# A change to a kernel

A Trainium2 kernel in raw Bass. Each change is traced through the code before it is run; then its result is given, and at the end why.

## The inputs

From the reference program:

~~~python
kernel_name = 'mk_conv_preact_d2_conv_nhwc256_51bfb6'
~~~

The reference program's inputs, by name, type and shape:

~~~text
x: float32 [2, 128, 256, 256]
L0_conv_w_in: float32 [768, 256]
L0_conv_b_in: float32 [768]
L0_conv_w_out: float32 [256, 256]
L0_conv_b_out: float32 [256]
L1_conv_w_f1: float32 [128, 128]
L1_conv_b_f1: float32 [128]
L1_conv_w_f2: float32 [64, 128]
L1_conv_b_f2: float32 [64]
L1_conv_w_v: float32 [128, 128]
L1_conv_b_v: float32 [128]
~~~

## The kernel

This version passes the check below. Parts that the changes do not touch are left out, as marked.

~~~python
import numpy as np
import concourse.bass as bass
from concourse import mybir
from contextlib import ExitStack
def preact_attention_warp_kernel(nc, x, w_in_t, b_in_cols, b_in_v, w_out_t, b_out_rows,
                                 w_f1_t, b_f1_col, w_f2_t, b_f2_rows, w_v_t, b_v_rows,
                                 grid_rows, unit_shift, row_pick, head_rows, half_sign, cell_bias, out):
    f32 = mybir.dt.float32
    i32 = mybir.dt.int32
    ALU = mybir.AluOpType
    ACT = mybir.ActivationFunctionType
    X = mybir.AxisListType.X
    ds = bass.ds
    B, T, F, C = x.shape
    P = 128
    NF, NC_ = F // P, C // P
    HEADS, BAND = 4, 16
    D = C // HEADS
    SCALE = float(D) ** -0.5
    WIN = P + 2 * BAND
    WLO = [0, F - WIN]
    MASKED = -1e30
    GROUPS, EPS = 32, 1e-5
    GS = C // GROUPS
    H, W = F, C
    WH = 32
    CI = T // WH
    ENTRY = 4 * CI
    WW = 26
    NG = WH - WW
    ROWS = T * F // P
    SR = 16
    SCH = ROWS // SR
    TR = 4
    TCH = H // TR
    UR, UC = 16, 32
    BR = P // UC
    UB = UR // BR
    TX = W // UC
    UNITS = (H // UR) * TX
    QR, QT = 20, 19
    XW, XM, YM = 64, 16, 17
    HR = QR + 2 * UR - BR
    YT = QT + HR + 1
    PENALTY = 66.0
    STEPS_U = WW // 2
    HALF = STEPS_U // 2
    LEAD, SLOTS = 3, 4
    SPOT = 128
    assert WW % 2 == 0 and QR * CI <= SPOT
    XE, YE = W + XW, H + YT
    VR = 32
    JG = VR // (2 * TR)
    NGR = TCH // (2 * JG)
    NGH = UB * NG
    NFB = WW * 2
    PAIRS = UNITS // 2
    x1 = nc.dram_tensor("x1_scratch", [B, T, F, C], f32).ap()
    tables = [nc.dram_tensor(f"neighbour_table_{b}", [H * W * NG, ENTRY], f32).ap() for b in range(B)]
    windows = [nc.dram_tensor(f"window_table_{b}", [WW, XE, YE * CI], f32).ap() for b in range(B)]
    bf16 = mybir.dt.bfloat16
    ctx = ExitStack()
    with ctx:
        def sb(name, shape, dt=f32):
            return ctx.enter_context(nc.sbuf_tensor(name, shape, dt))
        def sem(name):
            return ctx.enter_context(nc.semaphore(name))
# ... lines 68 to 71 left out
                def take(shape):
                    n = int(np.prod(shape[1:]))
                    at[0] += n
                    assert at[0] <= words, (name, at[0])
                    flat = space[:, at[0] - n:at[0]]
                    names = "abcde"[:len(shape) - 1]
                    if len(names) == 1:
                        return flat
                    return flat.rearrange(f"p ({' '.join(names)}) -> p {' '.join(names)}",
                                          **dict(zip(names, shape[1:])))
# ... lines 82 to 84 left out
        stats_space, rows_space, att_space, vrows_space, warp_space = (space(at) for at in (0, 0, 11264, 9216, 0))
# ... lines 86 to 95 left out
        bv = sb("bv", [P, T])
        ident = sb("ident", [P, P])
        averager = sb("averager", [P, P])
        mask = sb("mask", [P, 2, WIN])
        grid = sb("grid", [P, UR * UC])
        shift = sb("shift", [P, UNITS])
# ... lines 102 to 121 left out
        g_rstd = sb("g_rstd", [P, GROUPS])
        diag = sb("diag", [P, NC_, P])
        mean_c = [sb(f"mean_c{k}", [P, C]) for k in range(2)]
        rstd_c = [sb(f"rstd_c{k}", [P, C]) for k in range(2)]
        att_scale = sb("att_scale", [P, B, NC_])
        att_shift = sb("att_shift", [P, B, NC_])
        x_in = att_space([P, 2, NF, C])
        xn = att_space([P, NC_, F])
        qk = att_space([P, 4, F])
        v = att_space([P, 2, NF, C])
        sm = att_space([P, HEADS, 2, WIN])
        nmax = sb("nmax", [P, HEADS, 2])
        ex = att_space([P, HEADS, 2, WIN])
        esum = sb("esum", [P, HEADS, 2])
        rsum = sb("rsum", [P, HEADS, 2])
        PSTEP = F + WLO[1]
        prob = sb("prob", [P, HEADS, 2 * PSTEP])
        pt = att_space([P, HEADS, 2, F])
        att_t = att_space([P, NC_, F])
        x_bo = att_space([P, 2, NF, C])
        x1_out = att_space([P, 2, NF, C])
        t_in = rows_space([P, 2, TR, W])
        t_u = rows_space([P, 2, TR, W + 1])
        t_in0 = sb("t_in0", [P, W])
        t_u0 = sb("t_u0", [P, W + 1])
        entries = sb("entries", [P, TR, 2, NG * ENTRY])
        vrows = vrows_space([P, 2, 2, WW, VR, CI])
        w_in = sb("w_in", [P, 4, UR, UC])
        w_u = sb("w_u", [P, UR, UC])
        hmid = sb("hmid", [P, UB * P])
        mean_hmid = sb("mean_hmid", [P, 1])
        mean_rep = sb("mean_rep", [P, P])
        centre = sb("centre", [P, WH, 2])
# ... lines 155 to 175 left out
        SHP = [P, UB, 2, NG]
# ... lines 177 to 192 left out
        FB = [P, 2, WW]
# ... lines 194 to 203 left out
        pair_bank = [ctx.enter_context(nc.psum_tensor(f"banks{k}", [P, 2, 512], f32)) for k in (0, 2, 4)]
        bank = [pair_bank[k // 2][:, k % 2, :] for k in range(6)]
        bank += [ctx.enter_context(nc.psum_tensor(f"bank{k}", [P, 512], f32)) for k in (6, 7)]
        consts_loaded = sem("consts_loaded")
        consts_built = sem("consts_built")
        N_LOADED, N_BUILT = 17 * 16, 4
# ... lines 210 to 291 left out
        CENTRE_LINKS = 22
        CENTRE_MAX = 2.0 ** 20
        HIDDEN_AT, FLOW_AT, TRANSPOSES_AT, TURN_AT, COUNT_AT = 2, 3, 4, 6, STEPS_U - 1
        RELU_AT, HATS_AT = 3, STEPS_U - 2
        FINISH_AT = 7
        PREP_QUOTA = (2, 0, 0, 0, 1, 2, 2, 1, 3, 2, 3, 2, 2) + (0,) * (STEPS_U - 13)
        COMBINE_QUOTA = (1, 2, 2) + (0,) * (STEPS_U - 3)
        AGAIN = -(-YT // VR)
        PEEL = AGAIN + AGAIN % 2
        AGAINS = [-(-AGAIN // 2), AGAIN // 2]
        N_VSTORES = [3 * (H // VR // 2) + 3 * n for n in AGAINS]
        ATT_LINKS, TABLE_LINKS, PREP_LINKS, STATS_LINKS = 8, 2, 22, (9, 5)
        REFETCH_LINKS = 38 * UB
        def scores_of(h, w):
            z = h // 2 * 2 + w
            k, at = (3 + h % 2, z * WIN) if z < 3 else (5, h % 2 * WIN)
            return bank[k][:, at:at + WIN]
        def wait(eng, s, value):
            if not (isinstance(value, int) and value <= 0):
                eng.wait_ge(s, value)
        class Chain:
            def __init__(self, eng, s, base):
                self.eng, self.s, self.base, self.n = eng, s, base, 0
            def link(self, ins):
                self.n += 1
                ins.then_inc(self.s, 1)
                self.eng.wait_ge(self.s, self.base + self.n)
            def later(self, ins):
                self.n += 1
                ins.then_inc(self.s, 1)
                yield
                self.eng.wait_ge(self.s, self.base + self.n)
            def mark(self, ins):
                self.n += 1
                ins.then_inc(self.s, 1)
            def settle(self):
                yield
                self.eng.wait_ge(self.s, self.base + self.n)
        class Steps(Chain):
            def __init__(self, eng, s, base, begun):
                Chain.__init__(self, eng, s, base)
                self.begun = begun
            def link(self, ins):
                Chain.link(self, ins)
                self.eng.sem_inc(self.begun, 1)
        def schedule(eng, stats_body, stats_end, front, step, att_loads, table_begin, table_chunk,
                     table_end, warp_begin, warp_unit, warp_end):
            for b in range(B):
# ... lines 340 to 355 left out
                def group(g, par):
                    for j in range(JG):
                        table_chunk(b, g, par, j, 0), table_chunk(b, g, par, j, 1)
# ... lines 359 to 365 left out
                warp_begin(b)
                def warp_pairs(first, last=False):
                    for par in (0, 1):
                        for k in (0, 1):
                            warp_unit(b, first + par, par, k, last=last and par == 1 and k == 1)
# ... lines 371 to 375 left out
        def tile_at(pair, k):
            return 2 * (pair // TX) + k, pair % TX
        def after(pair, par, k):
            return (pair, par, 1) if k == 0 else (pair + 1, 1 - par, 0)
        def ahead(pair, par, k):
            return (pair, par, 0) if k else (pair - 1, 1 - par, 1)
        def begins(pair, k):
            return isinstance(pair, int) and pair == 0 and k == 0
        def step_at(par, k, i):
            return (2 * par + k) * STEPS_U + i
        def hats_of(par, k, i):
            return hx[:, step_at(par, k, i) % SLOTS]
        def window_bank(par, k, i):
            return pair_bank[1 + step_at(par, k, i) % 2]
        HY_PARTS = ((0, HALF), (HALF, STEPS_U))
        def hats_y(k, part):
            lo, hi = HY_PARTS[part]
            return hy[:, k, lo * 2 * UB:hi * 2 * UB, :]
        def stats_source(s):
            src = (x if s % 2 == 0 else x1)[s // 2]
            return src.rearrange("t f c -> (t f) c").rearrange("(p r) c -> p r c", p=P)
        block = ctx.enter_context(nc.Block())
        @block.sync
        def _(sp):
            for dst, src in ((win, w_in_t.rearrange("(k p) o -> p k o", p=P)),
# ... lines 401 to 404 left out
                             (halves_of, half_sign), (cell, cell_bias)):
                sp.dma_start(dst.ap(), src).then_inc(consts_loaded, 16)
            def stats_body(s, i):
                src = stats_source(s)
                if s % 2 and isinstance(i, int) and i == 0:
                    for k in range(2):
                        sp.wait_ge(x1_stored[k], 16 * (T // 2) * (s // 2 + 1))
                for k in range(2):
                    wait(sp, rows_read, s * SCH + 2 * i + k - 1)
                    sp.dma_start(rows_in[:, k], src[:, ds((2 * i + k) * SR, SR), :]).then_inc(rows_loaded[k], 16)
            def load_x(b, t, k):
                sp.dma_start(x_in[:, k], x[b, t].rearrange("(q p) c -> p q c", p=P)).then_inc(x_loaded[k], 16)
            def att_loads(b):
                wait(sp, x_bo_ready, b * T)
                wait(sp, xt_done, b * T)
                load_x(b, 0, 0)
                load_x(b, 1, 1)
            def load_next(b, t, k):
                sp.wait_ge(x_bo_ready, b * T + t - 1)
                sp.wait_ge(xt_done, b * T + t - 1)
                load_x(b, t, k)
            def front(b, pair, k):
                load_next(b, 2, 0)
            def store_x1(b, t, k):
                sp.wait_ge(x1_ready, b * T + t + 1)
                sp.dma_start(x1[b, t].rearrange("(q p) c -> p q c", p=P), x1_out[:, k]).then_inc(x1_stored[k], 16)
            def step(b, pair, k, last=False):
                t = 2 * pair + k
                if not (isinstance(t, int) and t == 0):
                    store_x1(b, t - 1, 1 - k)
                if not (isinstance(t, int) and t + 3 >= T):
                    load_next(b, t + 3, 1 - k)
                if last:
                    store_x1(b, t, k)
            def load_t(b, c, k):
                sp.dma_start(t_in[:, k], x1[b, :, ds(c * TR, TR), :]).then_inc(t_loaded[k], 16)
            def table_begin(b):
                for k in range(2):
                    sp.wait_ge(x1_stored[k], 16 * (T // 2) * (b + 1))
                sp.wait_ge(rows_read, (2 * b + 2) * SCH)
                if b:
                    sp.wait_ge(t_u_ready, b * TCH)
                    sp.wait_ge(t_u0_ready, b)
                sp.dma_start(t_in0[:, :], x1[b, :, 0, :]).then_inc(t0_loaded, 16)
                load_t(b, 0, 0)
                load_t(b, 1, 1)
            def table_chunk(b, group, par, j, k):
                pair = JG * group + j
                c = 2 * pair + k
                if not (isinstance(c, int) and c + 2 >= TCH):
                    sp.wait_ge(t_u_ready, b * TCH + c + 1)
                    load_t(b, c + 2, k)
                if j == JG - 1 and k:
                    store_windows(b, group, par)
            def store_windows(b, group, par):
                sp.wait_ge(vrows_ready, (b * (H // VR) + group + 1) * VR)
                for x0, q, np_ in ((0, 0, P), (P, 1, P), (W, 0, XW)):
                    for below in (0, H):
                        if below and not (isinstance(group, int) and group * VR < YT):
                            continue
                        rows = min(VR, YT - group * VR) if below else VR
                        dst = windows[b].rearrange("h x y -> x h y")[x0:x0 + np_, :, ds((group * VR + below) * CI, rows * CI)]
                        sp.dma_start(dst, vrows[0:np_, par, q].rearrange("p h y c -> p h (y c)")[:, :, 0:rows * CI]
                                     ).then_inc(vrows_stored[par], 16)
            def load_w(b, pair, par, k):
                ty, tx = tile_at(pair, k)
                sp.dma_start(w_in[:, 2 * par + k], x1[b, :, ds(ty * UR, UR), ds(tx * UC, UC)]
                             ).then_inc(w_loaded[2 * par + k], 16)
            def load_windows(b, pair, par, heads):
                cells = windows[b].rearrange("h x e -> (h x e)")
                last = ((WW - 1) * XE + W - 1) * YE * CI + (H - 1) * CI
                for h in heads:
                    _, at = nc.values_load_multi_w_load_instructions(window_at[0:1, par, h:h + 2], engines=[sp.engine],
                                                                     min_val=0, max_val=last)
                    for j in range(2):
                        span = cells[ds(at[j], ((XW - 1) * YE + QT + HR) * CI)]
                        both = bass.AP(span.tensor, span.offset, [[QT * CI, 2], [YE * CI, XW], [1, HR * CI]])
                        sp.dma_start(win_v[:, par, h + j, :], both).then_inc(v_loaded[par], 16)
            def store_tile(b, pair, k):
                ty, tx = tile_at(pair, k)
                sp.wait_ge(y_ready, b * UNITS + 2 * pair + k + 1)
                sp.dma_start(out[b, :, ds(ty * UR, UR), ds(tx * UC, UC)],
                             y_out[:, k].rearrange("p (r c) -> p r c", c=UC)).then_inc(y_stored[k], 16)
            def warp_begin(b):
                load_w(b, 0, 0, 0)
                load_w(b, 0, 0, 1)
                for k in range(2):
                    sp.wait_ge(vrows_stored[k], 16 * (b + 1) * N_VSTORES[k])
                sp.wait_ge(offsets_ready, b * PAIRS + 1)
                sp.sem_inc(windows_begun, 1)
                load_windows(b, 0, 0, range(0, WW, 2))
            def warp_unit(b, pair, par, k, last=False):
                more = not (isinstance(pair, int) and pair + 1 >= PAIRS)
                if more:
# ... lines 499 to 508 left out
            def warp_end(b):
                store_tile(b, PAIRS - 1, 1)
            def nothing(*a, **k):
                pass
# ... lines 513 to 517 left out
            for k in range(TR):
                sp.wait_ge(table_stored[k], 16 * (H // TR) * B)
        @block.gpsimd
        def _(pool):
            chain = Chain(pool, pool_chain, 0)
            chain.link(pool.memset(ident[:, :], 0.0))
            pool.affine_select(out=ident[:, :], in_=ident[:, :], compare_op=ALU.not_equal, fill=1.0,
                               base=0, pattern=[[-1, P]], channel_multiplier=1).then_inc(consts_built, 1)
            pool.memset(averager[:, :], 1.0 / P)
            chain.link(pool.memset(mask[:, :, :], 0.0))
            for k in range(2):
                for sign in (1, -1):
                    chain.link(pool.affine_select(out=mask[:, k, :], in_=mask[:, k, :], compare_op=ALU.is_ge,
                                                  fill=MASKED, base=BAND + sign * (k * P - WLO[k]),
                                                  pattern=[[-sign, WIN]], channel_multiplier=sign))
            pool.memset(prob[:, :, :], 0.0).then_inc(consts_built, 1)
            chain.link(pool.iota(row_no[:, :], pattern=[[1, QR]], base=0, channel_multiplier=0,
                                 allow_small_or_imprecise_dtypes=True))
            chain.link(pool.iota(head_cells[:, :], pattern=[[1, WW]], base=0, channel_multiplier=0,
                                 allow_small_or_imprecise_dtypes=True))
            chain.link(pool.iota(block_row[:, :], pattern=[[BR, UB]], base=-YM, channel_multiplier=0,
                                 allow_small_or_imprecise_dtypes=True))
            chain.link(pool.iota(x_step[:, :], pattern=[[UC, TX]], base=0, channel_multiplier=0,
                                 allow_small_or_imprecise_dtypes=True))
            chain.link(pool.iota(tile_step[:, :], pattern=[[2 * UR, UNITS // TX // 2]], base=0, channel_multiplier=0,
                                 allow_small_or_imprecise_dtypes=True))
            chain.link(pool.iota(y_step[:, :], pattern=[[UR, UNITS // TX]], base=0, channel_multiplier=0,
                                 allow_small_or_imprecise_dtypes=True))
            chain.link(pool.memset(ones_col[:, :], 1.0))
            chain.link(pool.tensor_scalar(head_cells[:, :], head_cells[:, :], float(XE * YE), None, ALU.mult))
            pool.memset(near[:, :, :, :, :], 0.0).then_inc(consts_built, 1)
            pool.iota(head_no[:, :], pattern=[[1, NG]], base=0, channel_multiplier=0,
                      allow_small_or_imprecise_dtypes=True).then_inc(consts_built, 1)
            def floor_of(ch, dst, src, left):
                ch.link(pool.tensor_copy(fb_i[:, :, :], src))
                ch.link(pool.tensor_copy(dst, fb_i[:, :, :]))
                ch.link(pool.tensor_tensor(left, src, dst, ALU.subtract))
                ch.link(pool.tensor_scalar(fb_low[:, :, :], left, 0.0, None, ALU.is_lt))
                ch.link(pool.tensor_tensor(dst, dst, fb_low[:, :, :], ALU.subtract))
            def refetch(b, pair, k, u, ch):
                ty, tx = tile_at(pair, k)
                at = rel[:, k, u].rearrange("p (d h) -> p d h", d=2)[:, :, 0:WW]
                y_at, x_at = fb_at[:, 0, :], fb_at[:, 1, :]
                floor_of(ch, fb_floor[:, :, :], at, fb_frac[:, :, :])
                ch.link(pool.tensor_tensor(fb_frac[:, :, :], at, fb_floor[:, :, :], ALU.subtract))
                ch.link(pool.tensor_tensor(fb_at[:, :, :], fb_floor[:, :, :], origin[:, u], ALU.add))
                ch.link(pool.tensor_tensor(y_at, y_at, y_step[:, ds(ty, 1)].to_broadcast([P, WW]), ALU.add))
# ... lines 565 to 601 left out
            def refetch_unit(b, pair, k):
                m = b * UNITS + 2 * pair + k
                ch = Steps(pool, refetch_chain, m * REFETCH_LINKS, refetch_step)
                pool.wait_ge(reduced, (m + 1) * STEPS_U)
                pool.sem_inc(refetch_step, 1)
                for u in range(UB):
                    refetch(b, pair, k, u, ch)
                assert ch.n == REFETCH_LINKS, ch.n
# ... lines 610 to 640 left out
        def _(dve):
            dve.wait_ge(consts_loaded, N_LOADED)
            dve.wait_ge(consts_built, N_BUILT)
            both = wf2[:, :].rearrange("p (h d) -> p h d", d=2)
            for g in range(P // WH):
# ... lines 646 to 649 left out
            def stats_body(s, i):
                for k in range(2):
                    dve.wait_ge(rows_loaded[k], 16 * (s * (SCH // 2) + i + 1))
                    for g in range(GROUPS):
                        last = dve.bn_stats(bn[:, 2 * i + k, g, :], rows_in[:, k, :, g * GS:(g + 1) * GS])
                    last.then_inc(rows_read, 1)
            def stats_end(s):
# ... lines 657 to 674 left out
                last = dve.tensor_copy(rstd_c[s % 2][:, :].rearrange("p (g k) -> p g k", k=GS),
                                       g_rstd[:, :].unsqueeze(2).to_broadcast(per_c))
                if s % 2:
                    last.then_inc(stats_ready, 1)
# ... lines 679 to 681 left out
                wide = [P, NC_, P]
                idb = ident[:, :].unsqueeze(1).to_broadcast(wide)
                ch.link(dve.tensor_tensor(diag[:, :, :], rstd_c[s % 2][:, :].rearrange("p (k q) -> p k q", q=P),
                                          idb, ALU.mult))
                ch.link(dve.tensor_reduce(att_scale[:, b, :], diag[:, :, :], X, ALU.add))
                ch.link(dve.tensor_tensor(diag[:, :, :], mean_c[s % 2][:, :].rearrange("p (k q) -> p k q", q=P),
                                          diag[:, :, :], ALU.mult))
                dve.tensor_reduce(att_shift[:, b, :], diag[:, :, :], X, ALU.add, negate=True
                                  ).then_inc(stats_ready, 1)
            def nothing(*a, **k):
                pass
            def add_v_bias(b, t, k):
                dve.wait_ge(v_done, b * T + t + 1)
                dve.tensor_tensor(v[:, k], bank[1][:, :].rearrange("p (q c) -> p q c", q=NF),
                                  bv_in[:, :].unsqueeze(1).to_broadcast([P, NF, C]), ALU.add
                                  ).then_inc(v_ready, 1)
            def add_out_bias(b, t, pair, k):
                dve.wait_ge(x_loaded[k], 16 * (b * (T // 2) + pair + 1))
                wait(dve, x1_ready, b * T + t - 1)
                dve.tensor_tensor(x_bo[:, k], x_in[:, k], bo[:, :].unsqueeze(1).to_broadcast([P, NF, C]), ALU.add
                                  ).then_inc(x_bo_ready, 1)
            def residual(b, t, pair, k):
                n = b * T + t
                dve.wait_ge(y_done, n + 1)
                dve.wait_ge(x_bo_ready, n + 1)
                wait(dve, x1_stored[k], 16 * (b * (T // 2) + pair))
                dve.tensor_tensor(x1_out[:, k], bank[0][:, :].rearrange("p (q c) -> p q c", q=NF), x_bo[:, k],
                                  ALU.add).then_inc(x1_ready, 1)
            def front(b, pair, k):
                add_out_bias(b, 0, 0, 0)
                add_v_bias(b, 0, 0)
                add_out_bias(b, 1, 0, 1)
            def step(b, pair, k, last=False):
                t = 2 * pair + k
                n = b * T + t
                ch = Chain(dve, att_chain, n * ATT_LINKS)
                def probability(h):
                    dve.wait_ge(exp_done, n * HEADS + h + 1)
                    ch.link(dve.reciprocal(rsum[:, h, :], esum[:, h, :]))
                    dst = prob[:, h, :].rearrange("p (w k) -> p w k", w=2)[:, :, 0:WIN]
                    dve.tensor_tensor(dst, ex[:, h], rsum[:, h, :].unsqueeze(2).to_broadcast([P, 2, WIN]), ALU.mult
                                      ).then_inc(prob_ready, 1)
                for h in range(HEADS):
                    dve.wait_ge(scores_done, 4 * n + (1, 2, 4, 4)[h])
                    for w in range(2):
                        ins = dve.scalar_tensor_tensor(sm[:, h, w, :], scores_of(h, w), SCALE, mask[:, w, :], ALU.mult, ALU.add)
                    ch.link(ins)
                    dve.tensor_reduce(nmax[:, h, :], sm[:, h], X, ALU.max, negate=True).then_inc(max_ready, 1)
                for h in range(HEADS):
                    probability(h)
                first = isinstance(t, int) and t == 0
                if not first:
                    residual(b, t - 1, pair - (1 - k), 1 - k)
                if not last:
                    add_v_bias(b, t + 1, 1 - k)
                    if not first:
                        add_out_bias(b, t + 1, pair + k, 1 - k)
                for h in (1, 3):
                    dve.wait_ge(pt_done, n * HEADS + h + 1)
                    dve.tensor_copy(pt[:, h].rearrange("p j i -> p (j i)"), bank[3 + h % 3][:, :]
                                    ).then_inc(pt_ready[1], 1)
                if last:
                    residual(b, t, pair, k)
                assert ch.n == ATT_LINKS
            def normalise(ch, dst, src, s, shape):
                ch.link(dve.tensor_tensor(dst, src, mean_c[s % 2][:, :].unsqueeze(1).to_broadcast(shape), ALU.subtract))
                return dve.tensor_tensor(dst, dst, rstd_c[s % 2][:, :].unsqueeze(1).to_broadcast(shape), ALU.mult)
            def table_begin(b):
                ch = Chain(dve, table_begin_chain, b * 2)
                dve.wait_ge(stats_ready, 2 * b + 2)
                dve.wait_ge(t0_loaded, 16 * (b + 1))
                if b:
                    dve.wait_ge(value_done, b * (H + 1))
                ch.link(dve.tensor_tensor(t_u0[:, 0:W], t_in0[:, :], mean_c[1][:, :], ALU.subtract))
                ch.link(dve.tensor_tensor(t_u0[:, 0:W], t_u0[:, 0:W], rstd_c[1][:, :], ALU.mult))
                dve.tensor_copy(t_u0[:, W:W + 1], t_u0[:, 0:1]).then_inc(t_u0_ready, 1)
                table_norm(b, 0, 0)
            def table_norm(b, pair, k):
                c = 2 * pair + k
                m = b * TCH + c
                ch = Chain(dve, table_chain, m * TABLE_LINKS)
                dve.wait_ge(t_loaded[k], 16 * (b * (TCH // 2) + pair + 1))
                wait(dve, value_done, b * (H + 1) + c * TR - TR)
                ch.link(normalise(ch, t_u[:, k, :, 0:W], t_in[:, k], 2 * b + 1, [P, TR, W]))
                dve.tensor_copy(t_u[:, k, :, W:W + 1], t_u[:, k, :, 0:1]).then_inc(t_u_ready, 1)
            def table_chunk(b, group, par, j, k):
# ... lines 768 to 773 left out
                for r in range(TR):
                    row = c * TR + r
                    dve.wait_ge(value_done, b * (H + 1) + row + 1)
                    if j == 0 and k == 0 and r == 0:
                        wait(dve, vrows_stored[par], 16 * (b * N_VSTORES[par] + 3 * (group // 2) + 3 * (
                            min(group // 2, AGAINS[par]) if isinstance(group, int) else AGAINS[par])))
                    window_rows(r, par, (2 * j + k) * TR + r)
                    wait(dve, table_stored[r], 16 * (b * TCH + c))
                    table_top(r, r)
            def window_rows(k, par, slot):
                dve.tensor_tensor(vrows[:, par, :, :, slot, :],
                                  bank[2 + k][:, 0:2 * T].rearrange("p (q h c) -> p q h c", q=2, c=CI)[:, :, 0:WW, :],
                                  bv[:, 0:WW * CI].rearrange("p (h c) -> p h c", c=CI).unsqueeze(1)
                                  .to_broadcast([P, 2, WW, CI]), ALU.add).then_inc(vrows_ready, 1)
            def table_top(k, slot_bank):
                per = [P, 2, NG, CI]
                shift_by = bv[:, WW * CI:].rearrange("p (h c) -> p h c", c=CI).unsqueeze(1).to_broadcast(per)
                here = bank[2 + slot_bank][:, 0:2 * T].rearrange("p (q h c) -> p q h c", q=2, c=CI)[:, :, WW:, :]
                right = bank[2 + slot_bank][:, 2 * T:2 * T + 2 * NG * CI].rearrange("p (q h c) -> p q h c", q=2, c=CI)
                for s, src in enumerate((here, right)):
                    dst = entries[:, k].rearrange("p q (h e) -> p q h e", e=ENTRY)[:, :, :, s * CI:(s + 1) * CI]
                    last = dve.tensor_tensor(dst, src, shift_by, ALU.add)
                last.then_inc(top_ready, 1)
            def table_end(b):
                dve.wait_ge(value_done, (b + 1) * (H + 1))
                dve.wait_ge(table_stored[0], 16 * (b + 1) * TCH)
                table_top(0, 0)
            def normalised(b, k, tx):
                mean = mean_c[1][:, ds(tx * UC, UC)].unsqueeze(1).to_broadcast([P, UR, UC])
                rstd = rstd_c[1][:, ds(tx * UC, UC)].unsqueeze(1).to_broadcast([P, UR, UC])
                return mean, rstd
# ... lines 805 to 849 left out
            def offsets(b, pair, par):
                dve.tensor_tensor(window_at[0:1, par, :], x_off[0:1, ds(pair % TX, 1), :].rearrange("p t h -> p (t h)"),
                                  y_off[0:1, ds(pair // TX, 1), :].rearrange("p t h -> p (t h)"), ALU.add
                                  ).then_inc(offsets_ready, 1)
# ... lines 854 to 883 left out
                def y_diff(part):
                    lo, hi = HY_PARTS[part]
                    n = (hi - lo) * 2 * UB
                    dve.tensor_tensor(hats_y(k, part), row_at[:, lo:hi].rearrange("p i u h -> p (i u h)").unsqueeze(2)
                                      .to_broadcast([P, n, QR]),
                                      row_no[:, :].unsqueeze(1).to_broadcast([P, n, QR]), ALU.subtract
                                      ).then_inc(hy_diff, 1)
# ... lines 891 to 927 left out
            def take_count(m, k):
                dve.wait_ge(counted, m + 1)
                dve.tensor_copy(flag[0:1, k:k + 1], bank[6][0:1, 256:257]).then_inc(flag_ready, 1)
            def warp_begin(b):
                find_centres(b)
                for _ in prep(b, 0, 0, 0):
                    pass
            def finish(b, pair, par, k):
                m = b * UNITS + 2 * pair + k
                dve.wait_ge(warped_t, m + 1)
                wait(dve, y_stored[k], 16 * (b * PAIRS + pair))
                dve.tensor_tensor(y_out[:, k], bank[7][:, :], w_in[:, 2 * par + k].rearrange("p r c -> p (r c)"), ALU.add
                                  ).then_inc(y_ready, 1)
            def warp_end(b):
                for _ in combine(b, PAIRS - 1, 1):
                    pass
                finish(b, PAIRS - 1, 1, 1)
            def warp_unit(b, pair, par, k, last=False):
                m = b * UNITS + 2 * pair + k
                first = begins(pair, k)
# ... lines 948 to 950 left out
                def add_up(i):
                    dve.wait_ge(prod_ready, m * STEPS_U + i + 1)
                    dve.tensor_reduce(warped[:, k, :, 2 * i * CI:2 * (i + 1) * CI],
                                      prod[:, step_at(par, k, i) % 2].rearrange("p (u e y) -> p u e y", u=UB, y=QR),
                                      X, ALU.add).then_inc(reduced, 1)
# ... lines 956 to 1002 left out
        def _(pe):
            pe.wait_ge(consts_loaded, N_LOADED)
            pe.wait_ge(consts_built, N_BUILT)
            def nothing(*a, **k):
                pass
            def stats_end(s):
                for k, src in enumerate((part_mean, spread)):
                    pe.wait_ge(part_ready, 2 * s + k + 1)
                    nc.tensor.matmul(bank[1][:, 0:GROUPS], averager[:, :], src[:, :], start=True, stop=True
                                     ).then_inc(averaged, 1)
            def turn_x(b, t, pair, k):
                n = b * T + t
                pe.wait_ge(x_loaded[k], 16 * (b * (T // 2) + pair + 1))
                wait(pe, xn_ready, NC_ * n)
                if b and isinstance(t, int) and t == 0:
                    pe.wait_ge(flag_ready, b * UNITS)
                for c in range(NC_):
                    for q in range(NF):
                        last = nc.tensor.transpose(bank[6][:, c * F + q * P:c * F + (q + 1) * P],
                                                   x_in[:, k, q, c * P:(c + 1) * P], ident[:, :])
                last.then_inc(xt_done, 1)
            def project(b, t, k):
                n = b * T + t
                pe.wait_ge(xn_ready, NC_ * (n + 1))
                for j in range(4):
# ... lines 1028 to 1035 left out
                    for c in range(NC_):
                        last = nc.tensor.matmul(bank[2][:, j % 2 * F:(j % 2 + 1) * F], win[:, c, j * P:(j + 1) * P],
                                                xn[:, c, :], start=(c == 0), stop=(c == NC_ - 1))
                    last.then_inc(qk_done, 1)
            def project_out(b, t):
                n = b * T + t
                pe.wait_ge(att_ready, 2 * (n + 1))
                wait(pe, x1_ready, n)
                for q in range(NF):
                    for c in range(NC_):
                        ins = nc.tensor.matmul(bank[0][:, q * C:(q + 1) * C], att_t[:, c, q * P:(q + 1) * P],
                                               wout[:, c, :], start=(c == 0), stop=(c == NC_ - 1))
                ins.then_inc(y_done, 1)
            def front(b, pair, k):
                turn_x(b, 0, 0, 0)
                project(b, 0, 0)
                turn_x(b, 1, 0, 1)
            def step(b, pair, k, last=False):
# ... lines 1054 to 1056 left out
                for h, w in ((0, 0), (1, 0), (0, 1), (1, 1), (2, 0), (3, 0), (2, 1), (3, 1)):
                    lo = h % 2 * D
                    if (h, w) == (3, 1):
                        pe.wait_ge(scores_done, 4 * n + 3)
                    ins = nc.tensor.matmul(scores_of(h, w), qk[lo:lo + D, h // 2, w * P:(w + 1) * P],
                                           qk[lo:lo + D, 2 + h // 2, WLO[w]:WLO[w] + WIN], start=True, stop=True)
                    if h >= 2:
                        ins.then_inc(scores_done, 1)
                if not (isinstance(t, int) and t == 0):
                    project_out(b, t - 1)
                if not last:
                    project(b, t + 1, 1 - k)
                if not (isinstance(t, int) and t + 2 >= T):
                    turn_x(b, t + 2, pair + 1, k)
                for h in range(HEADS):
                    pe.wait_ge(prob_ready, n * HEADS + h + 1)
                    if h == 0:
                        pe.wait_ge(max_ready, (n + 1) * HEADS)
                    if h == 3:
                        pe.wait_ge(pt_ready[0], 2 * n + 1)
                    for w in range(2):
                        for j in range(2):
                            at = j * F + w * P
                            base = w * PSTEP - (WLO[w] if w else 0) + j * P
                            ins = nc.tensor.transpose(bank[3 + h % 3][:, at:at + P], prob[:, h, base:base + P],
                                                      ident[:, :])
                    ins.then_inc(pt_done, 1)
                pe.wait_ge(v_ready, n + (1 if last else 2))
                for h in range(HEADS):
                    pe.wait_ge(pt_ready[h % 2], 2 * n + h // 2 + 1)
                    lo = h % 2 * D
                    for j in range(2):
                        ins = nc.tensor.matmul(bank[1][lo:lo + D, h // 2 * F:(h // 2 + 1) * F],
                                               v[:, k, j, h * D:(h + 1) * D], pt[:, h, j, :],
                                               start=(j == 0), stop=(j == 1))
                    if h % 2:
                        ins.then_inc(att_done, 1)
                if last:
                    project_out(b, t)
            def values(rows, k):
                for q in range(2):
                    nc.tensor.matmul(bank[2 + k][:, q * T:(q + 1) * T], rows[:, q * P:(q + 1) * P], wv[:, :],
                                     start=True, stop=True)
                    at = 2 * T + q * NG * CI
                    ins = nc.tensor.matmul(bank[2 + k][:, at:at + NG * CI], rows[:, q * P + 1:(q + 1) * P + 1],
                                           wv[:, WW * CI:], start=True, stop=True)
                ins.then_inc(value_done, 1)
            def table_chunk(b, group, par, j, k):
                pair = JG * group + j
                c = 2 * pair + k
                pe.wait_ge(t_u_ready, b * TCH + c + 1)
                for r in range(TR):
                    wait(pe, top_ready, b * (H + 1) + c * TR + r - TR + 1)
                    values(t_u[:, k, r, :], r)
            def table_end(b):
                pe.wait_ge(t_u0_ready, b + 1)
                pe.wait_ge(top_ready, b * (H + 1) + H)
                values(t_u0, 0)
            def hidden(wait_for, value):
                pe.wait_ge(wait_for, value)
                nc.tensor.matmul(bank[6][:, :], wf1[:, :], w_u[:, :, :].rearrange("p r c -> p (r c)"),
                                 start=True, stop=True).then_inc(hmid_done, 1)
            def find_centres(b):
                if b:
                    pe.wait_ge(flag_ready, b * UNITS)
                hidden(mean_ready, 2 * b + 1)
                pe.wait_ge(mean_ready, 2 * b + 2)
                nc.tensor.matmul(bank[6][:, 0:2 * WH], mean_rep[:, :], wf2[:, :], start=True, stop=True
                                 ).then_inc(mean_done, 1)
            def hidden_layer(b, pair, k):
                m = b * UNITS + 2 * pair + k
                wait(pe, flag_ready, m)
                hidden(w_u_ready, m + 1)
            def flow(b, pair, k):
                m = b * UNITS + 2 * pair + k
                pe.wait_ge(hmid_ready, m + b + 2)
                nc.tensor.matmul(bank[6][:, :], posw[:, :], hmid[:, :], start=True, stop=True).then_inc(flow_done, 1)
            def turn(b, pair, k):
                m = b * UNITS + 2 * pair + k
                pe.wait_ge(rel_ready, m + 1)
                pe.sem_inc(turn_begun, 1)
                for u in range(UB):
                    ins = nc.tensor.transpose(bank[6][:, u * 2 * WH:(u + 1) * 2 * WH], rel_rows[0:2 * WH, u * P:(u + 1) * P],
                                              ident[0:2 * WH, 0:2 * WH])
                ins.then_inc(turned, 1)
            def count_outside(b, pair, k):
                m = b * UNITS + 2 * pair + k
                pe.wait_ge(outside_ready, m + 1)
                nc.tensor.matmul(bank[6][0:1, 256:257], any_out[:, :], ones_col[:, :], start=True, stop=True
                                 ).then_inc(counted, 1)
            def transposes(b, pair, k):
                m = b * UNITS + 2 * pair + k
                pe.wait_ge(warped_ready, m + 1)
                pe.wait_ge(reduced, (m + 1) * STEPS_U)
                pe.wait_ge(unit_fetched, m + 1)
                for u in range(UB):
                    ins = nc.tensor.transpose(bank[7][:, u * P:(u + 1) * P],
                                              warped[:, k, u, :], ident[:, :])
                ins.then_inc(warped_t, 1)
            def x_part(b, pair, k, i):
                m = b * UNITS + 2 * pair + k
                if i == 0:
                    pe.wait_ge(parts_ready, m + 1)
                wait(pe, xrep_read, m * STEPS_U + i)
                for j in (0, 1):
                    ins = nc.tensor.matmul(bank[j][:, :], selector[:, 2 * i + j, :], parts_of[:, k, :],
                                           start=True, stop=True)
                ins.then_inc(xrep_done, 1)
            def window_part(m, par, k, i):
                pe.wait_ge(hx_ready, m * STEPS_U + i + 1)
                wait(pe, prod_ready, m * STEPS_U + i - 1)
                hats, dst = hats_of(par, k, i), window_bank(par, k, i)
                for j in (0, 1):
                    for u in range(UB):
                        row, at = (k * UR + u * BR) * CI, (u % 2 * 2 + j) * SPOT
                        ins = nc.tensor.matmul(dst[:, u // 2, at:at + QR * CI], hats[:, j, u * P:(u + 1) * P],
                                               win_v[:, par, 2 * i + j, row:row + QR * CI], start=True, stop=True)
                ins.then_inc(window_done, 1)
            def warp_begin(b):
                find_centres(b)
                hidden_layer(b, 0, 0)
                flow(b, 0, 0)
                turn(b, 0, 0)
                for i in range(LEAD):
                    x_part(b, 0, 0, i)
                count_outside(b, 0, 0)
            def warp_unit(b, pair, par, k, last=False):
                m = b * UNITS + 2 * pair + k
                first = begins(pair, k)
# ... lines 1186 to 1205 left out
            def warp_end(b):
                transposes(b, PAIRS - 1, 1)
# ... lines 1208 to 1210 left out
        def _(act):
            act.wait_ge(consts_loaded, N_LOADED)
            def nothing(*a, **k):
                pass
            def stats_end(s):
                act.wait_ge(var_ready, s + 1)
                nc.scalar.activation(g_rstd[:, :], g_rstd[:, :], ACT.Sqrt).then_inc(std_ready, 1)
            def normalise(b, t):
                n = b * T + t
                act.wait_ge(xt_done, n + 1)
                wait(act, v_done, n)
                wait(act, qk_done, 4 * n)
                if isinstance(t, int) and t == 0:
                    act.wait_ge(stats_ready, 2 * b + 1)
                for c in range(NC_):
                    nc.scalar.activation(xn[:, c, :], bank[6][:, c * F:(c + 1) * F], ACT.Identity,
                                         bias=att_shift[:, b, c:c + 1], scale=att_scale[:, b, c:c + 1]
                                         ).then_inc(xn_ready, 1)
            def biases(b, t, part):
                n = b * T + t
                for j in (2 * part, 2 * part + 1):
                    act.wait_ge(qk_done, 4 * n + 2 * part + 2)
                    nc.scalar.activation(qk[:, j, :], bank[2][:, j % 2 * F:(j % 2 + 1) * F], ACT.Identity,
                                         bias=bqk[:, j:j + 1], scale=1.0).then_inc(qk_ready, 1)
            def front(b, pair, k):
                normalise(b, 0)
                biases(b, 0, 0)
                biases(b, 0, 1)
                normalise(b, 1)
            def exps(n, h):
                act.wait_ge(max_ready, n * HEADS + h + 1)
                for w in range(2):
                    ins = nc.scalar.activation(ex[:, h, w, :], sm[:, h, w, :], ACT.Exp, bias=nmax[:, h, w:w + 1],
                                               scale=1.0, accum_out=esum[:, h, w:w + 1])
                ins.then_inc(exp_done, 1)
            def step(b, pair, k, last=False):
                t = 2 * pair + k
                n = b * T + t
                exps(n, 0)
                exps(n, 1)
                exps(n, 2)
                if not last:
                    biases(b, t + 1, 0)
                exps(n, 3)
                if not last:
                    biases(b, t + 1, 1)
                for h in (0, 2):
                    act.wait_ge(pt_done, n * HEADS + h + 1)
                    nc.scalar.copy(pt[:, h].rearrange("p j i -> p (j i)"), bank[3 + h % 3][:, :]
                                   ).then_inc(pt_ready[0], 1)
                if not (isinstance(t, int) and t + 2 >= T):
                    normalise(b, t + 2)
                act.wait_ge(att_done, 2 * n + 2)
                for c in range(NC_):
                    nc.scalar.copy(att_t[:, c, :], bank[1][:, c * F:(c + 1) * F]).then_inc(att_ready, 1)
            def lower(b, row, k):
                act.wait_ge(top_ready, b * (H + 1) + row + 1)
                src = entries[:, k].rearrange("p q (h e) -> p (q h) e", e=ENTRY)[:, :, 0:2 * CI]
                dst = entries[:, (k - 1) % TR].rearrange("p q (h e) -> p (q h) e", e=ENTRY)[:, :, 2 * CI:]
                nc.scalar.copy(dst, src).then_inc(entry_ready, 1)
                act.wait_ge(entry_ready, b * H + row)
                at = tables[b].rearrange("(y q p h) e -> y p q (h e)", y=H, p=P, h=NG)
                act.dma_start(at[row - 1], entries[:, (k - 1) % TR]).then_inc(table_stored[(k - 1) % TR], 16)
            def table_chunk(b, group, par, j, k):
                pair = JG * group + j
                c = 2 * pair + k
                for r in range(TR):
                    if r or not (isinstance(c, int) and c == 0):
                        lower(b, c * TR + r, r)
                    else:
                        act.wait_ge(top_ready, b * (H + 1) + 1)
            def table_end(b):
                lower(b, H, 0)
            def relu_hidden(n):
                act.wait_ge(hmid_done, n)
                nc.scalar.activation(hmid[:, :], bank[6][:, :], ACT.Relu, bias=bf1[:, 0:1], scale=1.0
                                     ).then_inc(hmid_ready, 1)
            def y_abs(b, pair, k, part):
                m = b * UNITS + 2 * pair + k
                act.wait_ge(hy_diff, 2 * m + part + 1)
                both = hats_y(k, part).rearrange("p e y -> p (e y)")
                nc.scalar.activation(both, both, ACT.Abs).then_inc(hy_chain, 1)
            def y_relu(b, pair, k, part):
                m = b * UNITS + 2 * pair + k
                act.wait_ge(hy_chain, 2 * m + part + 1)
                both = hats_y(k, part).rearrange("p e y -> p (e y)")
                nc.scalar.activation(both, both, ACT.Relu, bias=1.0, scale=-1.0).then_inc(hy_ready, 1)
            def warp_begin(b):
                relu_hidden(b * (UNITS + 1) + 1)
                act.wait_ge(mean_ready, 2 * b + 2)
                relu_hidden(b * (UNITS + 1) + 2)
                for i in range(LEAD):
                    hats_x(b, 0, 0, 0, i)
                for part in (0, 1):
                    y_abs(b, 0, 0, part)
                for part in (0, 1):
                    y_relu(b, 0, 0, part)
            def hats_x(b, pair, par, k, i):
                m = b * UNITS + 2 * pair + k
                n = m * STEPS_U + i
                act.wait_ge(xrep_done, n + 1)
                wait(act, window_done, n - SLOTS + 1)
                nc.scalar.activation(hats_of(par, k, i).rearrange("p j i -> p (j i)"),
                                     pair_bank[0][:, :, :].rearrange("p j i -> p (j i)"), ACT.Abs,
                                     bias=cell[:, 0:1], scale=1.0).then_inc(xrep_read, 1)
                if not (begins(pair, k) and i == 0):
                    act.wait_ge(xrep_read, n)
                    finish_hats(par, k, i - 1)
            def finish_hats(par, k, i):
                hats = hats_of(par, k, i).rearrange("p j i -> p (j i)")
                nc.scalar.activation(hats, hats, ACT.Relu, bias=1.0, scale=-1.0).then_inc(hx_ready, 1)
            def warp_unit(b, pair, par, k, last=False):
                then, par_then, k_then = after(pair, par, k)
                for i in range(LEAD, STEPS_U if last else STEPS_U + LEAD):
# ... lines 1325 to 1341 left out
            def warp_end(b):
                pass
# ... lines 1344 to 1380 left out
def kernel(**inputs):
# ... lines 1382 to 1386 left out
    P = 128
# ... lines 1388 to 1404 left out
    args = [nc.dram_tensor(f"in_{n}", v.shape, _mybir.dt.from_np(v.dtype), kind="ExternalInput").ap()
            for n, v in arrays.items()]
    args.append(nc.dram_tensor("out", a["x"].shape, _mybir.dt.float32, kind="ExternalOutput").ap())
# ... lines 1408 to 1411 left out
~~~

## The check

Each version is built for the chip and then run in the instruction-level simulator with its race detector on. The run must end, and the outputs must be finite and agree with the reference within bounds. A version can fail by a data race, a semaphore race, a deadlock, NaN or inf, wrong values, a read of memory that it has not written, or a refusal by the build. The simulator fills memory that was never written with NaN and refuses most reads of bytes that still belong to an earlier tile.

## Change 1, to the kernel above

~~~diff
--- before.py
+++ after.py
@@ -19,6 +19,7 @@
     SCALE = float(D) ** -0.5
     WIN = P + 2 * BAND
     WLO = [0, F - WIN]
+    EDGE = WIN - P
     MASKED = -1e30
     GROUPS, EPS = 32, 1e-5
     GS = C // GROUPS
@@ -134,9 +135,8 @@
         ex = att_space([P, HEADS, 2, WIN])
         esum = sb("esum", [P, HEADS, 2])
         rsum = sb("rsum", [P, HEADS, 2])
-        PSTEP = F + WLO[1]
-        prob = sb("prob", [P, HEADS, 2 * PSTEP])
-        pt = att_space([P, HEADS, 2, F])
+        prob = sb("prob", [P, HEADS, 2, WIN])
+        pt = att_space([P, HEADS, F + EDGE])
         att_t = att_space([P, NC_, F])
         x_bo = att_space([P, 2, NF, C])
         x1_out = att_space([P, 2, NF, C])
@@ -530,7 +530,7 @@
                     chain.link(pool.affine_select(out=mask[:, k, :], in_=mask[:, k, :], compare_op=ALU.is_ge,
                                                   fill=MASKED, base=BAND + sign * (k * P - WLO[k]),
                                                   pattern=[[-sign, WIN]], channel_multiplier=sign))
-            pool.memset(prob[:, :, :], 0.0).then_inc(consts_built, 1)
+            pool.memset(prob[:, :, :, :], 0.0).then_inc(consts_built, 1)
             chain.link(pool.iota(row_no[:, :], pattern=[[1, QR]], base=0, channel_multiplier=0,
                                  allow_small_or_imprecise_dtypes=True))
             chain.link(pool.iota(head_cells[:, :], pattern=[[1, WW]], base=0, channel_multiplier=0,
@@ -718,8 +718,7 @@
                 def probability(h):
                     dve.wait_ge(exp_done, n * HEADS + h + 1)
                     ch.link(dve.reciprocal(rsum[:, h, :], esum[:, h, :]))
-                    dst = prob[:, h, :].rearrange("p (w k) -> p w k", w=2)[:, :, 0:WIN]
-                    dve.tensor_tensor(dst, ex[:, h], rsum[:, h, :].unsqueeze(2).to_broadcast([P, 2, WIN]), ALU.mult
+                    dve.tensor_tensor(prob[:, h], ex[:, h], rsum[:, h, :].unsqueeze(2).to_broadcast([P, 2, WIN]), ALU.mult
                                       ).then_inc(prob_ready, 1)
                 for h in range(HEADS):
                     dve.wait_ge(scores_done, 4 * n + (1, 2, 4, 4)[h])
@@ -738,7 +737,7 @@
                         add_out_bias(b, t + 1, pair + k, 1 - k)
                 for h in (1, 3):
                     dve.wait_ge(pt_done, n * HEADS + h + 1)
-                    dve.tensor_copy(pt[:, h].rearrange("p j i -> p (j i)"), bank[3 + h % 3][:, :]
+                    dve.tensor_copy(pt[:, h, :], bank[3 + h % 3][:, 0:F + EDGE]
                                     ).then_inc(pt_ready[1], 1)
                 if last:
                     residual(b, t, pair, k)
@@ -1074,21 +1073,26 @@
                         pe.wait_ge(max_ready, (n + 1) * HEADS)
                     if h == 3:
                         pe.wait_ge(pt_ready[0], 2 * n + 1)
-                    for w in range(2):
-                        for j in range(2):
-                            at = j * F + w * P
-                            base = w * PSTEP - (WLO[w] if w else 0) + j * P
-                            ins = nc.tensor.transpose(bank[3 + h % 3][:, at:at + P], prob[:, h, base:base + P],
-                                                      ident[:, :])
+                    dst = bank[3 + h % 3]
+                    nc.tensor.transpose(dst[:, 0:P], prob[:, h, 0, 0:P], ident[:, :])
+                    nc.tensor.transpose(dst[:, P:F], prob[:, h, 1, EDGE:WIN], ident[:, :])
+                    nc.tensor.transpose(dst[0:EDGE, F:F + EDGE], prob[P - EDGE:P, h, 0, P:WIN],
+                                        ident[P - EDGE:P, P - EDGE:P])
+                    ins = nc.tensor.matmul(dst[P - EDGE:P, F:F + EDGE], prob[0:EDGE, h, 1, 0:EDGE],
+                                           ident[0:EDGE, 0:EDGE], start=True, stop=True)
                     ins.then_inc(pt_done, 1)
                 pe.wait_ge(v_ready, n + (1 if last else 2))
                 for h in range(HEADS):
                     pe.wait_ge(pt_ready[h % 2], 2 * n + h // 2 + 1)
                     lo = h % 2 * D
-                    for j in range(2):
-                        ins = nc.tensor.matmul(bank[1][lo:lo + D, h // 2 * F:(h // 2 + 1) * F],
-                                               v[:, k, j, h * D:(h + 1) * D], pt[:, h, j, :],
-                                               start=(j == 0), stop=(j == 1))
+                    dst = bank[1][lo:lo + D, h // 2 * F:(h // 2 + 1) * F]
+                    of = lambda j, lo, hi: v[lo:hi, k, j, h * D:(h + 1) * D]
+                    nc.tensor.matmul(dst[:, 0:P], of(0, 0, P), pt[:, h, 0:P], start=True, stop=True)
+                    nc.tensor.matmul(dst[:, P:F], of(1, 0, P), pt[:, h, P:F], start=True, stop=True)
+                    nc.tensor.matmul(dst[:, P - EDGE:P], of(1, 0, EDGE), pt[0:EDGE, h, F:F + EDGE],
+                                     start=False, stop=True)
+                    ins = nc.tensor.matmul(dst[:, P:P + EDGE], of(0, P - EDGE, P), pt[P - EDGE:P, h, F:F + EDGE],
+                                           start=False, stop=True)
                     if h % 2:
                         ins.then_inc(att_done, 1)
                 if last:
@@ -1256,7 +1260,7 @@
                     biases(b, t + 1, 1)
                 for h in (0, 2):
                     act.wait_ge(pt_done, n * HEADS + h + 1)
-                    nc.scalar.copy(pt[:, h].rearrange("p j i -> p (j i)"), bank[3 + h % 3][:, :]
+                    nc.scalar.copy(pt[:, h, :], bank[3 + h % 3][:, 0:F + EDGE]
                                    ).then_inc(pt_ready[0], 1)
                 if not (isinstance(t, int) and t + 2 >= T):
                     normalise(b, t + 2)
~~~

### Trace

1. The hunks, in the diff's order.
   - `EDGE = WIN - P` is a new constant.
   - `prob` becomes `[P, HEADS, 2, WIN]` and `pt` becomes `[P, HEADS, F + EDGE]` in the attention space. `PSTEP` goes.
   - The Pool memset of `prob` takes four dims.
   - `probability` writes `prob[:, h]` directly.
   - The DVE copies of heads 1 and 3 read 288 columns of bank 4 or 3.
   - PE: four full transposes per head become two full ones, a 32-row transpose and a 32-row matmul in `bank[3 + h % 3]`.
   - PE: the value product in bank 1 becomes two full matmuls with `start=True` and two 32-row matmuls with `start=False`.
   - The ACT copies of heads 0 and 2 read 288 columns of bank 3 or 5.

2. Sizes. `bank[6]` receives `c * F + q * P` over a 512-word bank and `bank[0]` receives `q * C`, which fits F = C = 256. Then WIN = 160, WLO = [0, 96], EDGE = 32, D = 64, and F + EDGE = 288. The old `prob` row was 2 * 352 words per head and is now 320; the old `pt` was 512 and is now 288. Both shrink, so space closes. A remaining use of `PSTEP` is not among the printed lines.

3. Do the new blocks hold the right probabilities? Window 0 holds keys 0..159 for queries 0..127; window 1 holds keys 96..255 for queries 128..255. `prob[:, h, 0, 0:P]` transposed gives keys 0..127. `prob[:, h, 1, EDGE:WIN]` gives keys 128..255. The third block is queries 96..127 against keys 128..159, placed on partitions 0..31. The mask allows |key - query| up to 16, so only queries 112..127 reach key 128 and beyond, and the block contains them. The fourth is lhsT `prob[0:32, h, 1, 0:32]`, giving keys 96..127 by queries 128..159 on partitions 96..127. The geometry is right.

4. Operand legality. The third has both inputs at partition 96 and output at 0; the fourth has inputs at 0 and output at 96. The Trainium skill (TensorE) allows tile starts 0/32/64/96. `ident[96:128, 96:128]` is an identity. Output ends at column 288 of 512. No refusal follows.

5. Are unwritten PSUM words copied? The copies read `[:, 0:288]`, while columns 256..287 on partitions 32..95 get nothing from the new transposes. The scores wrote them: bank 3 and bank 4 up to column 480, bank 5 up to 320, on all 128 partitions. They are stale finite scores. The later matmuls read only `pt[0:EDGE, h, F:]` and `pt[P - EDGE:P, h, F:]`. No NaN enters.

6. Handshakes on banks 3 to 5. `max_ready` at (n+1)*4 holds the first transpose until the scores are consumed; head 3 reuses bank 3 after `pt_ready[0]` reaches 2n+1, which is ACT's copy of head 0. `pt_done` rides the last of four PE instructions, and matmuls complete in order. For n=0 the counts are 1, 2, 3, 4; for n=1 they are 5 to 8. Unchanged, and closed between engines.

7. Do the short instructions conflict inside PE? The third transpose uses array rows 96..127, the fourth matmul rows 0..31; both target `bank[3 + h % 3]`, with no wait between. They write different quadrants, 0 and 3. The Trainium skill (PSUM) quotes the vendor that different row tiles cannot access one bank at the same time, while its measured collisions are per bank and quadrant. This place alone is uncertain.

8. The value product, head 0: lo = 0, so `dst` is `bank[1][0:64, 0:256]`. Its third matmul takes `of(1, 0, EDGE)` with `pt[0:EDGE, ...]`: K = 32, rows 0..31, output partitions 0..63, columns 96..127. Its fourth takes `of(0, P - EDGE, P)` with `pt[P - EDGE:P, ...]`: K = 32, rows 96..127, the same partitions 0..63, columns 128..159. Both are in bank 1, same quadrants, different row tiles, back to back. Is there a wait between? The lines show none; `att_done` is incremented only after an odd head, and PE does not wait on it there. In-order completion does not stop overlap: disjoint row groups run concurrently. The skill reports that two row tiles of one tiling mode writing one bank and quadrant raise the collision error, at 4 or more columns per matmul; here it is 32 columns each.

9. The surrounding code confirms the need for such an order. Scores `(2, 1)` and `(3, 1)` both land in bank 5, from rows 0..63 and 64..127, and PE waits `scores_done, 4 * n + 3` on its own increment before `(3, 1)`. Other scores keep row 0 in bank 3 and row 64 in bank 4. The same pair in bank 1 repeats for heads 1, 2, 3 with lo = 64, 0, 64, each time without a wait. For a middle frame and the last nothing differs. The removed code used K = 128 throughout here, so it had no such pair.

10. Accumulation flags. Matmul 1 has `start=True` over columns 0..127 and sets their bits. Matmul 2 also has `start=True`, columns 128..255, same bank and quadrants. By the skill's PSUM page, this clears the bits of the whole 2 KiB bank on those quadrants, then sets 128..255. Matmul 3 with `start=False` on columns 96..127 finds clear bits and overwrites. Queries 96..127 keep only the edge contribution from keys 128..159 and lose the sum over keys 0..127. Matmul 4 on columns 128..159 finds set bits and adds correctly. Heads 2 and 3 show the same at columns 352..383. The resulting error is finite and certain, passing through `att_t`, `project_out` and `x1` to the output.

11. DVE and Pool remainder. The DVE write of `prob[:, h]` is a plain `[P, 2, 160]` write after the `ch.link` on `rsum`. Its reuse against the previous frame's transposes is covered by the next frame's scores chain, through `scores_done` from PE in order. Nothing new there.

12. Weighing. Two faults stand: the unordered row tiles in bank 1, and the cleared bits in bank 1. Both recur in every frame. The bank conflict arises while the run is under way, in the first attention step, whereas the wrong sums show only when outputs are compared. If row tiles are not examined by the race check, the finite wrong values remain as the failure. The forecast is a PSUM bank conflict between the two 32-row matmuls, with wrong values the close second.

Verdict before the run: it fails with a data race (chance of passing: 3 in 100).

### Result

The version was refused by the build.

~~~text
RuntimeError: I-26961: start=False matmul into banks0 outside an open accumulation group in that PSUM bank (none started, already stopped, or the data belongs to another group): missing start=True?
~~~

## Trying a fix

Step 10 reached the right matmuls. The message's `banks0` is the pair holding `bank[1]`; its `start=False` call is matmul 3, after two `start=True, stop=True` groups. Matmul 4 repeats the slip. Each edge must join its own open group. Step 8's unordered row tiles also need waits.

~~~diff
--- before.py
+++ after.py
@@ -207,4 +207,5 @@
         consts_loaded = sem("consts_loaded")
         consts_built = sem("consts_built")
+        edge_chain = sem("edge_chain")
         N_LOADED, N_BUILT = 17 * 16, 4
         pool_chain = sem("pool_chain")
@@ -1054,4 +1055,5 @@
                 n = b * T + t
                 pe.wait_ge(qk_ready, 4 * (n + 1))
+                edges = Chain(pe, edge_chain, n * (4 * HEADS))
                 for h, w in ((0, 0), (1, 0), (0, 1), (1, 1), (2, 0), (3, 0), (2, 1), (3, 1)):
                     lo = h % 2 * D
@@ -1077,6 +1079,6 @@
                     nc.tensor.transpose(dst[:, 0:P], prob[:, h, 0, 0:P], ident[:, :])
                     nc.tensor.transpose(dst[:, P:F], prob[:, h, 1, EDGE:WIN], ident[:, :])
-                    nc.tensor.transpose(dst[0:EDGE, F:F + EDGE], prob[P - EDGE:P, h, 0, P:WIN],
-                                        ident[P - EDGE:P, P - EDGE:P])
+                    edges.link(nc.tensor.transpose(dst[0:EDGE, F:F + EDGE], prob[P - EDGE:P, h, 0, P:WIN],
+                                                   ident[P - EDGE:P, P - EDGE:P]))
                     ins = nc.tensor.matmul(dst[P - EDGE:P, F:F + EDGE], prob[0:EDGE, h, 1, 0:EDGE],
                                            ident[0:EDGE, 0:EDGE], start=True, stop=True)
@@ -1088,8 +1090,8 @@
                     dst = bank[1][lo:lo + D, h // 2 * F:(h // 2 + 1) * F]
                     of = lambda j, lo, hi: v[lo:hi, k, j, h * D:(h + 1) * D]
-                    nc.tensor.matmul(dst[:, 0:P], of(0, 0, P), pt[:, h, 0:P], start=True, stop=True)
-                    nc.tensor.matmul(dst[:, P:F], of(1, 0, P), pt[:, h, P:F], start=True, stop=True)
-                    nc.tensor.matmul(dst[:, P - EDGE:P], of(1, 0, EDGE), pt[0:EDGE, h, F:F + EDGE],
-                                     start=False, stop=True)
+                    edges.link(nc.tensor.matmul(dst[:, 0:P], of(0, 0, P), pt[:, h, 0:P], start=True, stop=False))
+                    edges.link(nc.tensor.matmul(dst[:, P - EDGE:P], of(1, 0, EDGE), pt[0:EDGE, h, F:F + EDGE],
+                                                start=False, stop=True))
+                    edges.link(nc.tensor.matmul(dst[:, P:F], of(1, 0, P), pt[:, h, P:F], start=True, stop=False))
                     ins = nc.tensor.matmul(dst[:, P:P + EDGE], of(0, P - EDGE, P), pt[P - EDGE:P, h, F:F + EDGE],
                                            start=False, stop=True)
~~~

Each 128-column matmul now opens a group that its 32-column edge joins and stops before the next start clears bits. The new chain counts four links per head, 16 per frame, matching its base, and separates row tiles 0 and 96. The risks are a check that wants the stopping matmul to cover the whole group, one more semaphore, and the copies' stale words on partitions 32 to 95. The pass is more likely than not. Chance of passing: 66 in 100.

The patched version passed the check.

The run confirms that the regrouped additions with the new waits pass the check; the patched version was not run on a chip. The regrouping cures the refused flags. The waits add more order than needed: in `bank[1]`, the link on matmul 3 already stands before matmul 4. The links on the two 128-row matmuls are not needed for that pair. The change's smaller copies and blocks stay. No run tested the links apart from the regrouping.

## Why change 1 failed

The printed message sets the rule: a `start=False` matmul must fall inside an accumulation group that is still open in its PSUM bank. It names the instruction only as `I-26961`; in the printed lines, head 0's third matmul is the first that breaks this rule. Before the change, `start=(j == 0), stop=(j == 1)` wrote the same columns twice in a row, so every addition fell in its own open group, and all matmuls there took 128 rows. Changing only the stop flags would have left the second start clearing the bits before the edge term.

On a chip. This version was not run on a chip; there the bits cleared in step 10 would give wrong sums with no error from the flags, and the unordered row tiles of step 8 could collide. The build refuses this version, so no program exists and nothing reaches a chip.

The trace in hindsight. Step 10 reached the right matmuls and found the lost bits, but read only the start flags. It passed over `stop=True` on the two full matmuls. What it says of the fourth matmul's bits holds, but the message's rule also covers that one.

Step 12 then assumed that the run would get as far as the bank conflict or the comparison of outputs. It ranked a collision during the run first and wrong values second, and never weighed a refusal of the accumulation flags. Step 4's "No refusal follows" holds for the operands it looked at, which the patched version keeps; no step asked whether the check would refuse the flags.

The row-tile conflict of steps 8 and 12 was never run by itself, because the refusal came first. The patched version keeps the 32-row tiles and puts waits between them, so its pass does not show whether the check would have objected without those waits.

To carry over. When a change splits an accumulation into partial-width matmuls, list each matmul's start and stop flags per bank in issue order. Check that every `start=False` falls in a group still open, with no other start in that bank and quadrant in between.
